# A change to a kernel

A Trainium2 kernel in raw Bass. Each change is traced through the code before it is run; then its result is given, and at the end why.

## The inputs

The reference program's inputs, by name, type and shape:

~~~text
x: float32 [128, 128, 256]
ctx_1024: float32 [128, 128, 256]
mask_1x1xSxS2_ik0: int32 [1, 1, 128, 128]
g_xattn: float32 [1]
g_ffn: float32 [1]
L0_xattn_Wv: float32 [256, 256]
L0_xattn_bv: float32 [256]
L0_xattn_Wk: float32 [256, 256]
L0_xattn_bk: float32 [256]
L0_xattn_Wq: float32 [256, 256]
L0_xattn_bq: float32 [256]
L0_xattn_Wo: float32 [256, 256]
L0_xattn_bo: float32 [256]
L0_ffn_weight: float32 [256, 256]
L0_ffn_aux_weight1: float32 [256, 256]
L0_ffn_aux_weight2: float32 [256, 256]
L0_ffn_bias: float32 [256]
~~~

## The kernel

This version passes the check below. Parts that the changes do not touch are left out, as marked.

~~~python
from contextlib import ExitStack
import concourse.bass as bass
from concourse import mybir
F32 = mybir.dt.float32
F32R = mybir.dt.float32r
BF16 = mybir.dt.bfloat16
I32 = mybir.dt.int32
ACT = mybir.ActivationFunctionType
ALU = mybir.AluOpType
AX = mybir.AxisListType
P = 128
E = 256
KT = E // P
H = 16
D = E // H
G = 4
ROWS = 2 * D
SLOTS = H // G
PAIR = 2
TOK = PAIR * P
X_RING = 8
Y_RING = 4
V_RING = 3
EPS = 1e-5
FAR = 2.0 ** 100
def gated_xattn_block(nc, x, ctx, mask, g_xattn, g_ffn, Wv, bv, Wk, bk, Wq, bq, Wo, bo,
                      W1, W2, W3, b_ffn, out):
    NP = x.shape[0] // PAIR
    NB = NP * PAIR
    END = NP - 6
# ... lines 31 to 33 left out
    with ExitStack() as stack:
        def sb(name, shape, dt=F32):
            return stack.enter_context(nc.sbuf_tensor(name, shape, dt))
        def psum(name, shape):
            return stack.enter_context(nc.psum_tensor(name, shape, F32))
        def sem(name):
            return stack.enter_context(nc.semaphore(name))
# ... lines 41 to 54 left out
        ones_row = sb("ones_row", [1, P])
        c_eps, c_minus_half = sb("c_eps", [P, 2 * PAIR]), sb("c_minus_half", [P, 2 * PAIR])
        gates, tgates = sb("gates", [P, 2]), sb("tgates", [P, 2])
        x_in = [sb(f"x_in{i}", [P, PAIR, E]) for i in range(X_RING)]
# ... lines 59 to 76 left out
        ln_t = sb("ln_t", [P, 5, 2 * PAIR])
        ln_v = sb("ln_v", [P, 5, PAIR])
        a_recip = sb("a_recip", [P, PAIR, SLOTS, G])
        wT_s, w23_s, w123_s, wo_g = y[1], y[2], y[3], yn
        scratch_a = nc.dram_tensor("scratch_a", [2, P, KT * TOK], F32, kind="Internal").ap()
        scratch_r = nc.dram_tensor("scratch_r", [2 * G, KT * TOK], F32, kind="Internal").ap()
        scratch_y = nc.dram_tensor("scratch_y", [PAIR, P, E], F32, kind="Internal").ap()
        scratch_m = nc.dram_tensor("scratch_m", [2, 2 * H, P], F32, kind="Internal").ap()
# ... lines 85 to 87 left out
        Q_EARLY = 5
        BANK = {"cT": 1, "xT": 0, "k": 0, "q": 0, "v": 1, "yT": 2, "o": 2, "f": 2}
        def bank(name, p):
            if p == 0 and name == "xT":
                return ps_m[2]
            if p < Q_EARLY and name == "q":
                return ps_m[1]
            if p > Q_EARLY and name == "xT":
                return ps_m[2]
            if p < END and name == "f":
                return ps_m[0]
            if p == 0 and name == "v":
                return ps_x[:].rearrange("p s q -> p (s q)")
            if p >= NP - 4 and name == "o" or p == NP - 1 and name == "yT":
                return ps_m[1]
            if p >= NP - 5 and name == "yT" or p == NP - 1 and name == "f":
                return ps_m[0]
            return ps_m[BANK[name]]
        x_landed = [sem(f"x_landed{i}") for i in range(X_RING)]
        ctx_landed = [sem(f"ctx_landed{i}") for i in range(2)]
        y_stored = [sem(f"y_stored{i}") for i in range(Y_RING)]
        wk_landed, wq_landed, wv_landed, qk_bias_landed, mask_landed, gates_landed = (sem(n) for n in (
            "wk_landed", "wq_landed", "wv_landed", "qk_bias_landed", "mask_landed", "gates_landed"))
        ffn_landed, out_landed, bf_landed = sem("ffn_landed"), sem("out_landed"), sem("bf_landed")
        sa_landed, a_landed, den_landed, r_landed, wide_landed = (sem(n) for n in (
            "sa_landed", "a_landed", "den_landed", "r_landed", "wide_landed"))
        consts_ready, zeros_ready, ones_ready, spreads_ready, scales_ready, biases_ready = (sem(n) for n in (
            "consts_ready", "zeros_ready", "ones_ready", "spreads_ready", "scales_ready", "biases_ready"))
        w_high, wk_ready, wq_ready, wv_ready, far_ready, far_turned, farT_ready = (sem(n) for n in (
            "w_high", "wk_ready", "wq_ready", "wv_ready", "far_ready", "far_turned", "farT_ready"))
        product_done, product_kept, gates_ready, out_weight, bias_done, bo_ready, out_high, wo_ready, wf_ready, bv_ready = (
            sem(n) for n in ("product_done", "product_kept", "gates_ready", "out_weight", "bias_done", "bo_ready", "out_high",
                             "wo_ready", "wf_ready", "bv_ready"))
        (ctx_turned, cT_high, cT_ready, xT_done, xT_high, xT_ready, yT_done, yT_high, yT_ready, k_done, k_ready, q_done,
         q_ready, v_done, v_ready, o_done, y_ready, f_done, f_kept, f_biased, th_ready, th_gated, res_ready, stat1_ready,
         stat2_ready, recip_ready, a_norm_ready, aT_high, aT_ready, x_biased) = (sem(n) for n in (
             "ctx_turned", "cT_high", "cT_ready", "xT_done", "xT_high", "xT_ready", "yT_done", "yT_high", "yT_ready", "k_done",
             "k_ready", "q_done", "q_ready", "v_done", "v_ready", "o_done", "y_ready", "f_done", "f_kept", "f_biased", "th_ready",
             "th_gated", "res_ready", "stat1_ready", "stat2_ready", "recip_ready", "a_norm_ready", "aT_high", "aT_ready",
             "x_biased"))
        xn_ready, yn_ready = sem("xn_ready"), sem("yn_ready")
        a_turned, a_inverted, a_divided, a_turned_back = sem("a_turned"), sem("a_inverted"), sem("a_divided"), sem("a_turned_back")
        (s_done, max_ready, max_turned, t_done, t_masked, probs_ready, pv_done, a_ready) = (sem(n) for n in (
            "s_done", "max_ready", "max_turned", "t_done", "t_masked", "probs_ready", "pv_done", "a_ready"))
        yn_stored, y_blocks_landed, y_turned = sem("yn_stored"), sem("y_blocks_landed"), sem("y_turned")
        max_stored = [sem(f"max_stored{i}") for i in range(2)]
        max_landed = [sem(f"max_landed{i}") for i in range(2)]
        ln_step, ln_v_step, x_step, y_step = sem("ln_step"), sem("ln_v_step"), sem("x_step"), sem("y_step")
        IDENT = 2
        RSTD = 8
        block = stack.enter_context(nc.Block())
        def wait(eng, semaphore, value):
            if value > 0:
                eng.wait_ge(semaphore, value)
        def is_pair(p):
            return 0 <= p < NP
        def is_batch(i):
            return 0 <= i < NB
        def yn_of(p):
            return ctx_in[0] if p == NP - 1 else yn
        def yT_of(p):
            return xT if p == NP - 1 else yT
        def th_of(p):
            return xn if p == NP - 1 else th
        FIRST_TURNED = NB - 4
        def turned_a(i):
            if i < NB - 2:
                return ps_m[0][:]
            return ps_s[:, i - NB + 3].rearrange("p s q -> p (s q)")
        def divided_a(p):
            return ctx_T[p - NP + 2][:].rearrange("p k t -> p (k t)").rearrange("p (n e) -> p n e", n=PAIR)
        def turned_back_a(p):
            return ps_s[:, 0 if p == NP - 2 else 3].rearrange("p s q -> p (s q)")
        def aT_of(p):
            return cT if p == NP - 2 else aT
        def flat(a):
            return a.rearrange("p a b -> p (a b)")
        def heads_of(slot):
            return [(j, (slot // 2) * 2 * G + 2 * j + slot % 2) for j in range(G)]
        @block.sync
        def _(sp):
            def load_weight(dst, src, landed):
                sp.dma_start(dst[:], src.rearrange("(k p) n -> p k n", p=P)).then_inc(landed, 16)
            def load_column(dst, src, landed):
                sp.dma_start(dst[:], src.rearrange("(k p) -> p k", p=P), allow_slow_non_contiguous=True).then_inc(landed, 16)
            def load_x(p):
                wait(sp, y_ready, p - X_RING + 1)
                sp.dma_start(x_in[p % X_RING][:], x_v[:, p]).then_inc(x_landed[p % X_RING], 16)
            def load_ctx(p):
                wait(sp, ctx_turned, p - 1)
                if p == 0:
                    sp.dma_start(ctx_in[0][:], ctx_v[:, 0]).then_inc(ctx_landed[0], 16)
                    return
                for a in range(G):
                    rows = slice(a * 32, (a + 1) * 32)
                    sp.dma_start(ctx_in[p % 2][rows].rearrange("c n (b e) -> c (n b) e", e=64),
                                 ctx[PAIR * p:PAIR * (p + 1), :, a * 64:(a + 1) * 64].rearrange("n (b c) e -> c (n b) e", c=32)
                                 ).then_inc(ctx_landed[p % 2], 16)
# ... lines 186 to 200 left out
            def wo_rows(src, m):
                return src.rearrange("(m j a d) n -> m a j d n", m=KT, a=2, d=D)[m]
# ... lines 203 to 215 left out
            def write_reciprocals(p):
                sp.wait_ge(recip_ready, p + 1)
                wait(sp, wide_landed, 16 * p)
                sp.dma_start(scratch_r, den_r[:]).then_inc(r_landed, 16)
            def read_wide(p):
                sp.wait_ge(r_landed, 16 * (p + 1))
                wait(sp, a_norm_ready, p)
                sp.dma_start(den_wide[:], scratch_r.unsqueeze(1).to_broadcast([2 * G, D, KT * TOK])).then_inc(wide_landed, 16)
            def write_a(p):
                sp.wait_ge(a_ready, 2 * p + 2)
                wait(sp, a_landed, 16 * p)
                sp.dma_start(scratch_a.rearrange("a r c -> r a c"),
                             a_den[p % 2][:].rearrange("p a m n q -> p a (m n q)")).then_inc(sa_landed, 16)
            def read_den(p):
                sp.wait_ge(a_ready, 2 * p + 2)
                wait(sp, recip_ready, p)
                for a in range(2):
                    sp.dma_start(den[a * 64:(a + 1) * 64], a_den[p % 2][D::ROWS, a].rearrange("j m n q -> j (m n q)")).then_inc(den_landed, 16)
            def read_a(p):
                sp.wait_ge(sa_landed, 16 * (p + 1))
                wait(sp, a_norm_ready, p)
                rows = scratch_a.rearrange("a (j r) c -> (a j) r c", j=G)
                sp.dma_start(a_rows[:], rows[:, 0:D, :]).then_inc(a_landed, 16)
            def write_max(i):
                sp.wait_ge(max_turned, i + 1)
                sp.dma_start(scratch_m[i % 2].rearrange("h (g q) -> g h q", g=G), max_T[i % 2][:]).then_inc(max_stored[i % 2], 16)
            def read_max(i):
                sp.wait_ge(max_stored[i % 2], 16 * (i // 2 + 1))
                heads = scratch_m[i % 2][0:H].rearrange("(j m a) q -> a j m q", j=G, a=2)
                for a in range(2):
                    slots = q_aug[i // 2 % 2][D * (1 - a)::ROWS, i % 2].rearrange("p (m a) q -> p a m q", a=2)
                    sp.dma_start(slots[:, a], heads[a]).then_inc(max_landed[i % 2], 16)
            def write_y(p):
                sp.wait_ge(yn_ready, PAIR * (p + 1))
                wait(sp, y_blocks_landed, 16 * G * p)
                sp.dma_start(scratch_y.rearrange("n s e -> s n e"), yn[:]).then_inc(yn_stored, 16)
            def read_y(p):
                sp.wait_ge(yn_stored, 16 * (p + 1))
                wait(sp, y_turned, p)
                for a in range(G):
                    sp.dma_start(y_blocks[a * 32:(a + 1) * 32].rearrange("c n (b e) -> c (n b) e", e=64),
                                 scratch_y[:, :, a * 64:(a + 1) * 64].rearrange("n (b c) e -> c (n b) e", c=32)
                                 ).then_inc(y_blocks_landed, 16)
            def store(p):
                sp.wait_ge(res_ready, p + 1)
                sp.dma_start(out_v[:, p], y[p % Y_RING][:]).then_inc(y_stored[p % Y_RING], 16)
            load_first()
            load_later()
            for t in range(NP):
# ... lines 265 to 285 left out
                if is_pair(t - 2):
                    read_wide(t - 2)
            y3, y2, y1, last = NP - 4, NP - 3, NP - 2, NP - 1
            store(NP - 7)
            store(NP - 6)
            store(NP - 5)
            store(y3)
            store(y2)
            store(y1)
            store(last)
            for i in range(Y_RING):
                sp.wait_ge(y_stored[i], 16 * (NP // Y_RING))
        @block.gpsimd
        def _(pool):
            for tile, value in ((c_eps, EPS), (c_minus_half, -0.5)):
                nc.gpsimd.memset(tile[:], value)
            nc.gpsimd.memset(ident[:], 0.0).then_inc(consts_ready, 1)
            pool.wait_ge(consts_ready, 1)
            nc.gpsimd.affine_select(out=ident[:], in_=ident[:], compare_op=ALU.not_equal, fill=1.0, base=0,
                                    pattern=[[-1, P]], channel_multiplier=1).then_inc(consts_ready, 1)
            def rstd(run):
                vp, r, a, b, nm = (ln_t[:, j, :] for j in range(5))
                moments = stat2[run % 2][:].rearrange("p a b z -> p (a b) z")
                mean, var = moments[:, :, 0], moments[:, :, 1]
                nc.gpsimd.tensor_tensor(vp, var, c_eps[:], ALU.add).then_inc(ln_step, 1)
                pool.wait_ge(ln_step, RSTD * run + 1)
                nc.gpsimd.tensor_tensor(r, vp, c_minus_half[:], ALU.pow).then_inc(ln_step, 1)
                pool.wait_ge(ln_step, RSTD * run + 2)
                nc.gpsimd.tensor_tensor(a, r, r, ALU.mult).then_inc(ln_step, 1)
                pool.wait_ge(ln_step, RSTD * run + 3)
                nc.gpsimd.tensor_tensor(b, a, vp, ALU.mult).then_inc(ln_step, 1)
                pool.wait_ge(ln_step, RSTD * run + 4)
                nc.gpsimd.tensor_scalar(a, b, -0.5, 1.5, ALU.mult, ALU.add).then_inc(ln_step, 1)
                pool.wait_ge(ln_step, RSTD * run + 5)
                nc.gpsimd.tensor_tensor(r, r, a, ALU.mult).then_inc(ln_step, 1)
                pool.wait_ge(ln_step, RSTD * run + 6)
                nc.gpsimd.tensor_tensor(a, mean, r, ALU.mult).then_inc(ln_step, 1)
                pool.wait_ge(ln_step, RSTD * run + 7)
                nc.gpsimd.tensor_scalar(nm, a, -1.0, None, ALU.mult).then_inc(ln_step, 1)
                pool.wait_ge(ln_step, RSTD * run + 8)
            def normalise(which, dst, src, ready):
                for i in range(PAIR):
                    j = which * PAIR + i
                    nc.gpsimd.tensor_scalar(dst[:, i, :], src[:, i, :], ln_t[:, 1, j:j + 1], ln_t[:, 4, j:j + 1],
                                            ALU.mult, ALU.add).then_inc(ready, 1)
            def normalise_x(p):
                wait(pool, xT_done, p)
                pool.wait_ge(x_landed[p % X_RING], 16 * (p // X_RING + 1))
                normalise(0, xn, x_in[p % X_RING], xn_ready)
            def normalise_y(p):
                if p <= END + 1:
                    wait(pool, yn_stored, 16 * p)
                else:
                    pool.wait_ge(yT_done, p - 1 - END)
                pool.wait_ge(y_ready, p + 1)
                normalise(1, yn, y[p % Y_RING], yn_ready)
            def add_out_bias(p):
                if p == 0:
                    pool.wait_ge(bo_ready, 1)
                pool.wait_ge(xn_ready, PAIR * (p + 1))
                tile = x_in[p % X_RING][:]
                nc.gpsimd.tensor_tensor(tile, tile, bo_wide[:].unsqueeze(1).to_broadcast([P, PAIR, E]), ALU.add).then_inc(x_biased, 1)
            def low_of_ctx(p):
                pool.wait_ge(cT_high, p + 1)
                nc.gpsimd.tensor_tensor(flat(cT[:, 1]), flat(ctx_T[p % 2][:]), flat(cT[:, 0]), ALU.subtract).then_inc(cT_ready, 1)
            def divide_a(p):
                pool.wait_ge(a_landed, 16 * (p + 1))
                pool.wait_ge(wide_landed, 16 * (p + 1))
                wait(pool, aT_ready, p)
                nc.gpsimd.tensor_tensor(a_norm[:], a_rows[:], den_wide[:], ALU.mult).then_inc(a_norm_ready, 1)
            def low_of_a(p):
                pool.wait_ge(aT_high, p + 1)
                wait(pool, o_done, p)
                nc.gpsimd.tensor_tensor(flat(aT[:, 1]), a_norm[:], flat(aT[:, 0]), ALU.subtract).then_inc(aT_ready, 1)
            def add_ffn_bias(p):
                if p == 0:
                    pool.wait_ge(bf_landed, 16)
                pool.wait_ge(f_kept, p + 1)
                nc.gpsimd.tensor_tensor(th[:], th[:], bf_wide[:].unsqueeze(1).to_broadcast([P, PAIR, E]), ALU.add).then_inc(f_biased, 1)
            def finish(p):
                pool.wait_ge(th_gated, p + 1)
                tile = flat(y[p % Y_RING][:])
                nc.gpsimd.tensor_tensor(tile, tile, flat(th[:]), ALU.add).then_inc(res_ready, 1)
            nc.gpsimd.memset(neg_max[:], 0.0).then_inc(zeros_ready, 1)
            pool.wait_ge(stat1_ready, 1)
            rstd(0)
            normalise_x(0)
            nc.gpsimd.memset(ones_row[:], 1.0).then_inc(ones_ready, 1)
            nc.gpsimd.memset(v_ones[0][:].rearrange("p a b c -> p (a b c)"), 1.0).then_inc(ones_ready, 1)
            pool.wait_ge(stat1_ready, 2)
            rstd(1)
            normalise_x(1)
            for i in range(1, V_RING):
                nc.gpsimd.memset(v_ones[i][:].rearrange("p a b c -> p (a b c)"), 1.0).then_inc(ones_ready, 1)
            for t in range(NP):
                if t > 0 and is_pair(t + 1):
                    low_of_ctx(t + 1)
                if is_pair(t - 6):
                    add_ffn_bias(t - 6)
                if is_pair(t - 3):
                    divide_a(t - 3)
                if is_pair(t - 6):
                    finish(t - 6)
                if t == NP - 1:
                    for p in range(t - 2, NP):
                        add_out_bias(p)
                if is_pair(t + 2):
                    pool.wait_ge(stat1_ready, t + 3)
                if is_pair(t - 4):
                    pool.wait_ge(stat2_ready, t - 3)
                rstd(t + 2)
                if is_pair(t + 2):
                    normalise_x(t + 2)
                if is_pair(t - 4):
                    normalise_y(t - 4)
                if is_pair(t - 3):
                    low_of_a(t - 3)
                if is_pair(t - 2) and t < NP - 1:
                    add_out_bias(t - 2)
            for p in range(NP - 4, NP - 1):
                pool.wait_ge(stat2_ready, p + 1)
                rstd(p + 6)
                normalise_y(p)
            pool.wait_ge(ln_v_step, 1)
            nc.gpsimd.tensor_tensor(ln_v[:, 1, :], ln_v[:, 0, :], c_minus_half[:, 0:PAIR], ALU.pow).then_inc(ln_v_step, 1)
        @block.tensor
        def _(pe):
            PARTS = ((0, 0), (0, 1), (1, 0))
            TERMS = [(k, a, b) for k in range(KT) for a, b in PARTS]
            def transposes(dst, src):
                for k in range(KT):
                    for b in range(PAIR):
                        last = nc.tensor.transpose(dst[:, k * TOK + b * P:k * TOK + (b + 1) * P], src[:, b, k * P:(k + 1) * P], ident[:])
                return last
            def project_T(dst, w, src):
                for m in range(KT):
                    for n, (k, a, b) in enumerate(TERMS):
                        last = nc.tensor.matmul(dst[:, m * TOK:(m + 1) * TOK], w[:, a, k, m * P:(m + 1) * P], src[:, b, k, :],
                                                start=(n == 0), stop=(n == len(TERMS) - 1))
                return last
            def project(dst, src, w):
                for i in range(PAIR):
                    for n, (k, a, b) in enumerate(TERMS):
                        last = nc.tensor.matmul(dst[:, i * E:(i + 1) * E], src[:, a, k, i * P:(i + 1) * P], w[:, b, k, :],
                                                start=(n == 0), stop=(n == len(TERMS) - 1))
                return last
            def turn_first_ctx():
                pe.wait_ge(ctx_landed[0], 16)
                for k in range(KT):
                    for b in range(PAIR):
                        last = nc.tensor.transpose(bank("cT", 0)[:, k * TOK + b * P:k * TOK + (b + 1) * P],
                                                   ctx_in[0][:, b, k::KT], ident[:])
                last.then_inc(ctx_turned, 1)
            def turn_x(p):
                if p <= Q_EARLY:
                    wait(pe, k_ready, p)
                else:
                    pe.wait_ge(y_ready, p - 5)
                pe.wait_ge(xn_ready, PAIR * (p + 1))
                transposes(bank("xT", p), xn).then_inc(xT_done, 1)
            def turn_a(i):
                p, n = i // 2, i % 2
                pe.wait_ge(a_ready, i + 1)
                if i == FIRST_TURNED:
                    pe.wait_ge(k_ready, NP)
                    pe.wait_ge(f_kept, END)
                elif i == FIRST_TURNED + 1:
                    pe.wait_ge(a_divided, 1)
                else:
                    pe.wait_ge(t_masked, NB)
                for slot in range(SLOTS):
                    last = nc.tensor.transpose(turned_a(i)[:, slot * P:(slot + 1) * P], a_den[p % 2][:, slot % 2, slot // 2, n, :], ident[:])
                last.then_inc(a_turned, 1)
            def turn_a_back(p):
                pe.wait_ge(t_masked, NB)
                pe.wait_ge(a_divided, PAIR * (p - NP + 3))
                transposes(turned_back_a(p), divided_a(p)).then_inc(a_turned_back, 1)
            def turn_y(p):
                pe.wait_ge(k_ready, NP)
                if p == NP - 5:
                    pe.wait_ge(a_divided, 2)
                wait(pe, yT_ready, p if p < NP - 1 else 0)
                pe.wait_ge(yn_ready, PAIR * (p + 1))
                for k in range(KT):
                    for b in range(PAIR):
                        last = nc.tensor.transpose(bank("yT", p)[:, k * TOK + b * P:k * TOK + (b + 1) * P],
                                                   yn_of(p)[:, b, k::KT], ident[:])
                last.then_inc(yT_done, 1)
            def make_k(p):
                if p == 0:
                    pe.wait_ge(wk_ready, 1)
                if p > 0:
                    pe.wait_ge(xT_ready, p + 1)
                if p >= Q_EARLY:
                    pe.wait_ge(q_ready, p + 1)
                pe.wait_ge(cT_ready, p + 1)
                project_T(bank("k", p), wk_s, cT).then_inc(k_done, 1)
            def make_q(p):
                if p == 0:
                    pe.wait_ge(wq_ready, 1)
                if p == 1:
                    pe.wait_ge(q_ready, 1)
                if 1 < p < Q_EARLY:
                    pe.wait_ge(v_ready, p)
                if p >= Q_EARLY:
                    wait(pe, f_kept, p - 6)
                pe.wait_ge(xT_ready, p + 1)
                project_T(bank("q", p), wq_s, xT).then_inc(q_done, 1)
            def make_v(p, part):
                if p == 0:
                    pe.wait_ge(wv_ready, 1)
                    pe.wait_ge(cT_ready, 1)
                if 0 < p < Q_EARLY:
                    pe.wait_ge(q_ready, p + 1)
                if p >= Q_EARLY:
                    pe.wait_ge(v_ready, p)
                    pe.wait_ge(cT_ready, p + 1)
                dst = bank("v", p)
                products = [(i, n) for i in range(PAIR) for n in range(len(TERMS))]
                first = 9 if p < Q_EARLY else 7
                for i, n in products[:first] if part == 0 else products[first:]:
                    k, a, b = TERMS[n]
                    last = nc.tensor.matmul(dst[:, i * E:(i + 1) * E], cT[:, a, k, i * P:(i + 1) * P], wv_s[:, b, k, :],
                                            start=(n == 0), stop=(n == len(TERMS) - 1))
                if part == 1:
                    last.then_inc(v_done, 1)
            def make_o(p):
                if p == 0:
                    pe.wait_ge(wo_ready, 1)
                if p < END + 2:
                    if p + 5 > Q_EARLY:
                        pe.wait_ge(xT_ready, min(p + 6, NP))
                else:
                    pe.wait_ge(v_ready, NP)
                    if p > END + 2:
                        pe.wait_ge(y_ready, p)
                pe.wait_ge(aT_ready, p + 1)
                project(bank("o", p), aT_of(p), wo_s).then_inc(o_done, 1)
            def make_f(p):
                if p == 0:
                    pe.wait_ge(wf_ready, 1)
                if p < END:
                    pe.wait_ge(k_ready, p + 7)
                elif p == END:
                    pe.wait_ge(y_ready, p + 2)
                elif p < NP - 1:
                    pe.wait_ge(f_biased, p)
                pe.wait_ge(yT_ready, p + 1)
                project(bank("f", p), yT_of(p), wf_s).then_inc(f_done, 1)
# ... lines 535 to 553 left out
            def scores_T(i):
                p, n = i // 2, i % 2
                pe.wait_ge(max_landed[i % 2], 32 * (i // 2 + 1))
                if i < NB - 1:
                    pe.wait_ge(max_ready, i + 2)
                else:
                    pe.wait_ge(t_masked, i)
                for s in range(SLOTS):
# ... lines 562 to 566 left out
            def weigh_values(i):
                p, n = i // 2, i % 2
                pe.wait_ge(v_ready, p + 1)
                pe.wait_ge(probs_ready, i + 1)
                wait(pe, a_ready, i)
                for s in range(SLOTS):
                    for j, h in heads_of(s):
                        last = nc.tensor.matmul(ps_x[j * ROWS:(j + 1) * ROWS, s, :], v_ones[p % V_RING][:, n, h, :],
                                                probs[i % 2][:, j, s, :], start=True, stop=True, tile_position=(0, j * ROWS))
                last.then_inc(pv_done, 1)
            def turn_weight(w):
                for k in range(KT):
                    for j in range(KT):
                        last = nc.tensor.transpose(ps_m[2][:, j * E + k * P:j * E + (k + 1) * P], w[:, k, j * P:(j + 1) * P], ident[:])
                last.then_inc(product_done, 1)
            def multiply(w_T, rhs, rows):
                for m in range(KT):
                    for k in range(KT):
                        last = nc.tensor.matmul(ps_m[2][:, m * E:(m + 1) * E], w_T[:, k, rows[m]], rhs[:, k, :],
                                                start=(k == 0), stop=(k == KT - 1))
                last.then_inc(product_done, 1)
# ... lines 588 to 622 left out
            for t in range(NP):
                for half in range(2):
# ... lines 625 to 629 left out
                    if half == 0:
                        if is_pair(t - 4):
                            make_o(t - 4)
                        if t + 1 < Q_EARLY:
                            make_q(t + 1)
                    else:
                        if t == NP - 1:
                            weigh_values(i - 2)
                        if t + 1 < Q_EARLY:
                            make_v(t + 1, 0)
                        elif is_pair(t + 1):
                            make_k(t + 1)
                    if is_batch(i - 1):
                        scores_T(i - 1)
                    if half == 0:
                        if t + 1 < Q_EARLY:
                            make_k(t + 1)
                        elif is_pair(t + 1):
                            make_q(t + 1)
                            make_v(t + 1, 0)
                    else:
                        if t == NP - 1:
                            turn_a(FIRST_TURNED)
                        if is_pair(t + 1):
                            make_v(t + 1, 1)
                        if is_pair(t + 2):
                            turn_x(t + 2)
                        if is_pair(t - 5):
                            make_f(t - 5)
                    product(i)
            y4, y3, y2, y1, last = (NP - n for n in range(5, 0, -1))
            scores_T(NB - 1)
            turn_a(NB - 3)
            weigh_values(NB - 2)
            make_o(y3)
            turn_a(NB - 2)
            turn_y(y4)
            weigh_values(NB - 1)
            turn_a_back(y1)
            make_o(y2)
            turn_a(NB - 1)
            make_f(y4)
            make_o(y1)
            turn_y(y3)
            turn_a_back(last)
            make_f(y3)
            turn_y(y2)
            make_o(last)
            make_f(y2)
            turn_y(y1)
            turn_y(last)
            make_f(y1)
            make_f(last)
        @block.scalar
        def _(act):
            def high(dst, src, done, count, ready):
                act.wait_ge(done, count)
                nc.scalar.activation(flat(dst[:, 0]), src, ACT.Copy).then_inc(ready, 1)
            def high_of_ctx(p):
                wait(act, k_done, p)
                wait(act, v_done, p)
                high(cT, flat(ctx_T[p % 2][:]) if p > 0 else bank("cT", 0)[:], ctx_turned, p + 1, cT_high)
            def high_of_x(p):
                wait(act, q_done, p)
                high(xT, bank("xT", p)[:], xT_done, p + 1, xT_high)
            def high_of_y(p):
                wait(act, f_done, p if p < NP - 1 else 0)
                if p <= END:
                    high(yT, flat(y_T[:]), y_turned, p + 1, yT_high)
                else:
                    high(yT_of(p), bank("yT", p)[:], yT_done, p - END, yT_high)
            def high_of_a(p):
                if p < NP - 2:
                    wait(act, o_done, p)
                    high(aT, a_norm[:], a_norm_ready, p + 1, aT_high)
                elif p == NP - 2:
                    act.wait_ge(k_done, NP)
                    act.wait_ge(v_done, NP)
                    high(cT, turned_back_a(p), a_turned_back, 1, aT_high)
                else:
                    act.wait_ge(o_done, p - 1)
                    high(aT, turned_back_a(p), a_turned_back, 2, aT_high)
            def spread(dst, src, scale, bias, ready):
                for m in range(KT):
                    for a in range(2):
                        last = nc.scalar.activation(dst[:, :, 2 * m + a, :], src[:, m * TOK:(m + 1) * TOK].rearrange("p (n q) -> p n q", q=P),
                                                    ACT.Identity, bias=bias[:, m, a:a + 1], scale=scale[:, a:a + 1])
                last.then_inc(ready, 1)
            def spread_k(p):
                act.wait_ge(k_done, p + 1)
                wait(act, t_done, 2 * (p - 1))
                spread(k_aug[p % 2], bank("k", p), parity, k_bias, k_ready)
            def spread_q(p):
                act.wait_ge(q_done, p + 1)
                wait(act, t_done, 2 * (p - 1))
                spread(q_aug[p % 2], bank("q", p), q_scale, q_bias, q_ready)
            def keep_v(p):
                if p < V_RING:
                    act.wait_ge(ones_ready, p + 2)
                act.wait_ge(v_done, p + 1)
                wait(act, pv_done, 2 * (p - V_RING + 1))
                nc.scalar.activation(v_ones[p % V_RING][:].rearrange("p n h c -> p (n h) c")[:, :, 0:D],
                                     bank("v", p)[:].rearrange("p (g d) -> p g d", d=D), ACT.Copy).then_inc(v_ready, 1)
            def exponents(i):
                act.wait_ge(t_masked, i + 1)
                tile = probs[i % 2][:].rearrange("p j s q -> p (j s q)")
                nc.scalar.activation(tile, tile, ACT.Exp).then_inc(probs_ready, 1)
            def keep_a(i):
                p, n = i // 2, i % 2
                act.wait_ge(pv_done, i + 1)
                wait(act, sa_landed, 16 * (p - 1))
                wait(act, den_landed, 32 * (p - 1))
                nc.scalar.activation(a_den[p % 2][:, :, :, n, :].rearrange("p a m q -> p m a q"),
                                     ps_x[:].rearrange("p (m a) q -> p m a q", a=2), ACT.Copy).then_inc(a_ready, 1)
            def keep_f(p):
                act.wait_ge(f_done, p + 1)
                wait(act, res_ready, p)
                nc.scalar.activation(flat(th[:]), bank("f", p)[:], ACT.Copy).then_inc(f_kept, 1)
            def tanh(p):
                act.wait_ge(f_biased, p + 1)
                nc.scalar.activation(flat(th_of(p)[:]), flat(th_of(p)[:]), ACT.Tanh).then_inc(th_ready, 1)
            def gate(p):
                act.wait_ge(th_ready, p + 1)
                nc.scalar.activation(flat(th[:]), flat(th[:]), ACT.Copy, scale=tgates[:, 1:2]).then_inc(th_gated, 1)
            def load_rows(dst, src, landed):
                nc.scalar.dma_start(dst[:], src.rearrange("(p k) n -> p k n", k=KT)).then_inc(landed, 16)
            def split(dst, src, landed):
                act.wait_ge(landed, 16)
                nc.scalar.activation(flat(dst[:, 0]), flat(src[:]), ACT.Copy).then_inc(w_high, 1)
# ... lines 759 to 772 left out
            for t in range(NP):
# ... lines 774 to 807 left out
                if t == 2:
                    act.wait_ge(out_weight, 1)
                    for dst, src in ((wo_s, wo_g), (wf_s, w123_s)):
                        nc.scalar.activation(flat(dst[:, 0]), flat(src[:]), ACT.Copy).then_inc(out_high, 1)
            y4, y3, y2, y1, last = (NP - n for n in range(5, 0, -1))
            exponents(NB - 2)
            keep_a(NB - 2)
            exponents(NB - 1)
            tanh(END)
            high_of_a(y2)
            high_of_y(y4)
            keep_a(NB - 1)
            high_of_a(y1)
            tanh(y4)
            high_of_a(last)
            high_of_y(y3)
            high_of_y(y2)
            tanh(y3)
            high_of_y(y1)
            tanh(y2)
            high_of_y(last)
            tanh(y1)
            tanh(last)
        @block.vector
        def _(dve):
            def setup_spreads():
                dve.wait_ge(consts_ready, IDENT)
                nc.vector.tensor_reduce(parity[:], ident[:].rearrange("p (j a d) -> p a j d", j=G, a=2), AX.XY, ALU.add)
                columns = ident[:].rearrange("p (j c) -> p c j", j=G)
                nc.vector.tensor_reduce(ident_sum[:], columns, AX.X, ALU.add)
                for m in range(KT):
                    for a in range(2):
                        last = nc.vector.tensor_reduce(one_row[:, m, a:a + 1], columns[:, D * (1 - a), :], AX.X, ALU.add)
                last.then_inc(spreads_ready, 1)
            def setup_biases():
                dve.wait_ge(spreads_ready, 1)
                nc.vector.tensor_copy(ident_4[:], ident_sum[:])
                dve.wait_ge(qk_bias_landed, 16 * 2)
                nc.vector.tensor_scalar(q_scale[:], parity[:], float(D) ** -0.5, None, ALU.mult).then_inc(scales_ready, 1)
                wide = [P, KT, 2]
                nc.vector.tensor_tensor(k_bias[:], bk_c[:].unsqueeze(2).to_broadcast(wide), parity[:].unsqueeze(1).to_broadcast(wide),
                                        ALU.mult).then_inc(scales_ready, 1)
                dve.wait_ge(scales_ready, 2)
                nc.vector.tensor_tensor(k_bias[:], k_bias[:], one_row[:], ALU.add)
                nc.vector.tensor_tensor(q_bias[:], bq_c[:].unsqueeze(2).to_broadcast(wide), q_scale[:].unsqueeze(1).to_broadcast(wide),
                                        ALU.mult).then_inc(biases_ready, 1)
            def rest(dst, src, high, count, ready):
                dve.wait_ge(high, count)
                nc.vector.tensor_tensor(flat(dst[:, 1]), flat(src[:]), flat(dst[:, 0]), ALU.subtract).then_inc(ready, 1)
            def setup_mask():
                dve.wait_ge(mask_landed, 16 * (1 + G))
                nc.vector.tensor_scalar(far_4[:].rearrange("p c k -> p (c k)"), mask_4[:].rearrange("p c k -> p (c k)"), 0, -FAR,
                                        ALU.is_equal, ALU.mult)
                nc.vector.tensor_scalar(far[:], mask_i[:], 0, -FAR, ALU.is_equal, ALU.mult).then_inc(far_ready, 1)
            def keep_far():
                dve.wait_ge(far_turned, 1)
                nc.vector.tensor_copy(far_T[:], ps_x[:, 0, :]).then_inc(farT_ready, 1)
            def keep_product(stage):
# ... lines 866 to 872 left out
                if stage == 3:
                    dve.wait_ge(gates_ready, 1)
                    nc.vector.tensor_scalar(flat(wo_g[:]), flat(wo_raw[:]), tgates[:, 0:1], None, ALU.mult).then_inc(out_weight, 1)
                if stage == 4:
                    dve.wait_ge(bias_done, 1)
                    nc.vector.tensor_scalar(bo_wide[:], ps_m[2][:, 0:E], tgates[:, 0:1], None, ALU.mult).then_inc(bo_ready, 1)
            def low(dst, src, high_ready, count, ready):
                dve.wait_ge(high_ready, count)
                nc.vector.tensor_tensor(flat(dst[:, 1]), src, flat(dst[:, 0]), ALU.subtract).then_inc(ready, 1)
            def turn_ctx(p):
                dve.wait_ge(ctx_landed[p % 2], 16 * G * (p // 2) + (16 if p % 2 == 0 else 16 * G))
                wait(dve, cT_ready, p - 1)
                nc.vector.transpose(ctx_T[p % 2][:].rearrange("p k (g c) -> p g k c", c=32),
                                    ctx_in[p % 2][:].rearrange("p n (b r k) -> p (n b) k r", k=KT, r=32)).then_inc(ctx_turned, 1)
            def low_of_ctx(p):
                low(cT, flat(ctx_T[p % 2][:]) if p > 0 else bank("cT", 0)[:], cT_high, p + 1, cT_ready)
            def low_of_x(p):
                low(xT, bank("xT", p)[:], xT_high, p + 1, xT_ready)
            def low_of_y(p):
                low(yT_of(p), flat(y_T[:]) if p <= END else bank("yT", p)[:], yT_high, p + 1, yT_ready)
            def turn_y(p):
                dve.wait_ge(y_blocks_landed, 16 * G * (p + 1))
                wait(dve, yT_ready, p)
                nc.vector.transpose(y_T[:].rearrange("p k (g c) -> p g k c", c=32),
                                    y_blocks[:].rearrange("p n (b r k) -> p (n b) k r", k=KT, r=32)).then_inc(y_turned, 1)
            def stats_of_x(p, i):
                dve.wait_ge(x_landed[p % X_RING], 16 * (p // X_RING + 1))
                wait(dve, stat1_ready, p - 1)
                nc.vector.bn_stats(stat6[:, p % 2, i, :], x_in[p % X_RING][:, i, :]).then_inc(x_step, 1)
            def moments_of_x(p):
                dve.wait_ge(x_step, PAIR * (p + 1))
                wait(dve, ln_step, RSTD * (p - 1))
                for i in range(PAIR):
                    last = nc.vector.bn_aggr(stat2[p % 2][:, 0, i, :], stat6[:, p % 2, i, :])
                last.then_inc(stat1_ready, 1)
            def maxima(i):
                dve.wait_ge(s_done, i + 1)
                wait(dve, max_turned, i)
                nc.vector.tensor_reduce(neg_max[:, 0:H].rearrange("p (j c) -> p j c", j=G), ps_s[:], AX.X, ALU.max,
                                        negate=True).then_inc(max_ready, 1)
            def turn_max(i):
                dve.wait_ge(max_ready, i + 1)
                wait(dve, max_stored[i % 2], 16 * (i // 2))
                nc.vector.transpose(max_T[i % 2][:], neg_max[:]).then_inc(max_turned, 1)
            def mask_transposed(i):
                dve.wait_ge(t_done, i + 1)
                wait(dve, pv_done, i - 1)
                nc.vector.tensor_tensor(probs[i % 2][:].rearrange("p j s q -> p (j s) q"),
                                        ps_s[:].rearrange("p j s q -> p (j s) q"),
                                        far_T[:].unsqueeze(1).to_broadcast([P, G * SLOTS, P]), ALU.add).then_inc(t_masked, 1)
            def add_residual(p):
                dve.wait_ge(o_done, p + 1)
                dve.wait_ge(x_biased, p + 1)
                wait(dve, y_stored[p % Y_RING], 16 * (p // Y_RING))
                nc.vector.tensor_tensor(flat(y[p % Y_RING][:]), bank("o", p)[:], flat(x_in[p % X_RING][:]), ALU.add).then_inc(y_ready, 1)
            def stats_of_y(p, i):
                dve.wait_ge(y_ready, p + 1)
                wait(dve, stat2_ready, p)
                nc.vector.bn_stats(stat6[:, 2, i, :], y[p % Y_RING][:, i, :]).then_inc(y_step, 1)
            def moments_of_y(p):
                dve.wait_ge(y_step, PAIR * (p + 1))
                wait(dve, ln_step, RSTD * (p + 5))
                for i in range(PAIR):
                    last = nc.vector.bn_aggr(stat2[p % 2][:, 1, i, :], stat6[:, 2, i, :])
                last.then_inc(stat2_ready, 1)
            def reciprocals(p):
                dve.wait_ge(den_landed, 32 * (p + 1))
                wait(dve, r_landed, 16 * p)
                nc.vector.reciprocal(den_r[:], den[:]).then_inc(recip_ready, 1)
            def divide_last_a(p):
                dve.wait_ge(a_landed, 16 * (p + 1))
                dve.wait_ge(wide_landed, 16 * (p + 1))
                dve.wait_ge(aT_ready, p)
                nc.vector.tensor_tensor(a_norm[:], a_rows[:], den_wide[:], ALU.mult).then_inc(a_norm_ready, 1)
            def divide_turned_a(i):
                n, run = i % 2, i - FIRST_TURNED + 1
                dve.wait_ge(a_turned, run)
                dve.wait_ge(cT_ready, NP)
                rows = turned_a(i).rearrange("p (s j c) -> p s j c", j=G, c=ROWS)
                nc.vector.reciprocal(a_recip[:, n], rows[:, :, :, D]).then_inc(a_inverted, 1)
                dve.wait_ge(a_inverted, run)
                nc.vector.tensor_tensor(divided_a(i // 2)[:, n].rearrange("p (s j d) -> p s j d", j=G, d=D), rows[:, :, :, 0:D],
                                        a_recip[:, n].unsqueeze(3).to_broadcast([P, SLOTS, G, D]), ALU.mult).then_inc(a_divided, 1)
            def low_of_last_a(p):
                low(aT_of(p), a_norm[:] if p < NP - 2 else turned_back_a(p), aT_high, p + 1, aT_ready)
            def bias_f(p):
                if p == END:
                    dve.wait_ge(res_ready, p)
                dve.wait_ge(f_done, p + 1)
                if END < p < NP - 1:
                    dve.wait_ge(res_ready, p)
                nc.vector.tensor_tensor(flat(th_of(p)[:]).rearrange("p (a b) -> p a b", a=PAIR), bank("f", p)[:].rearrange("p (a b) -> p a b", a=PAIR),
                                        bf_wide[:].unsqueeze(1).to_broadcast([P, PAIR, E]), ALU.add).then_inc(f_biased, 1)
            def finish_last(p):
                dve.wait_ge(th_ready, p + 1)
                tile = flat(y[p % Y_RING][:])
                nc.vector.scalar_tensor_tensor(tile, flat(th_of(p)[:]), tgates[:, 1:2], tile, ALU.mult, ALU.add).then_inc(res_ready, 1)
            def normalise_last_y(p, meanwhile):
                dve.wait_ge(stat2_ready, p + 1)
                vp, r, a, b, nm = (ln_v[:, j, :] for j in range(5))
                mean, var = stat2[p % 2][:, 1, :, 0], stat2[p % 2][:, 1, :, 1]
                nc.vector.tensor_tensor(vp, var, c_eps[:, 0:PAIR], ALU.add).then_inc(ln_v_step, 1)
                bias_f(meanwhile)
                dve.wait_ge(ln_v_step, 2)
                nc.vector.tensor_tensor(a, r, r, ALU.mult).then_inc(ln_v_step, 1)
                dve.wait_ge(ln_v_step, 3)
                nc.vector.tensor_tensor(b, a, vp, ALU.mult).then_inc(ln_v_step, 1)
                dve.wait_ge(ln_v_step, 4)
                nc.vector.tensor_scalar(a, b, -0.5, 1.5, ALU.mult, ALU.add).then_inc(ln_v_step, 1)
                dve.wait_ge(ln_v_step, 5)
                nc.vector.tensor_tensor(r, r, a, ALU.mult).then_inc(ln_v_step, 1)
                dve.wait_ge(ln_v_step, 6)
                nc.vector.tensor_tensor(a, mean, r, ALU.mult).then_inc(ln_v_step, 1)
                dve.wait_ge(ln_v_step, 7)
                nc.vector.tensor_scalar(nm, a, -1.0, None, ALU.mult).then_inc(ln_v_step, 1)
                dve.wait_ge(ln_v_step, 8)
                for i in range(PAIR):
                    nc.vector.tensor_scalar(yn_of(p)[:, i, :], y[p % Y_RING][:, i, :], r[:, i:i + 1], nm[:, i:i + 1],
                                            ALU.mult, ALU.add).then_inc(yn_ready, 1)
            for i in range(2):
                nc.vector.memset(stat2[i][:].rearrange("p a b c -> p (a b c)"), 1.0)
            setup_spreads()
            stats_of_x(0, 0)
            stats_of_x(0, 1)
            moments_of_x(0)
            low_of_ctx(0)
            rest(wk_s, wk_raw, w_high, 1, wk_ready)
            setup_biases()
            rest(wq_s, wq_raw, w_high, 2, wq_ready)
            rest(wv_s, wv_raw, w_high, 3, wv_ready)
            stats_of_x(1, 0)
            stats_of_x(1, 1)
            moments_of_x(1)
            low_of_x(0)
            setup_mask()
            stats_of_x(2, 0)
            stats_of_x(2, 1)
            moments_of_x(2)
            turn_ctx(1)
            low_of_ctx(1)
            low_of_x(1)
            keep_far()
            dve.wait_ge(zeros_ready, 1)
            for t in range(NP):
                if t > 0 and is_pair(t + 1):
                    low_of_x(t + 1)
                if is_pair(t + 3):
                    stats_of_x(t + 3, 0)
                    if t >= Q_EARLY:
                        stats_of_x(t + 3, 1)
                if t >= Q_EARLY and is_pair(t + 2):
                    moments_of_x(t + 2)
                if t >= Q_EARLY and is_pair(t + 2):
                    turn_ctx(t + 2)
                if is_batch(2 * t):
                    maxima(2 * t)
                if t < Q_EARLY:
                    turn_ctx(t + 2)
                turn_max(2 * t)
# ... lines 1032 to 1048 left out
                if t < Q_EARLY:
                    stats_of_x(t + 3, 1)
                turn_max(2 * t + 1)
                if is_pair(t - 2):
                    reciprocals(t - 2)
                if is_pair(t - 5):
                    low_of_y(t - 5)
                if t == 3:
                    rest(wf_s, w123_s, out_high, 2, wf_ready)
                if is_batch(2 * t):
                    mask_transposed(2 * t)
                keep_product(2 * t + 1)
            y4, y3, y2, y1, last = (NP - n for n in range(5, 0, -1))
            divide_turned_a(NB - 4)
            mask_transposed(NB - 1)
            divide_turned_a(NB - 3)
            bias_f(END)
            divide_last_a(y2)
            add_residual(y3)
            stats_of_y(y3, 0)
            stats_of_y(y3, 1)
            moments_of_y(y3)
            low_of_last_a(y2)
            divide_turned_a(NB - 2)
            finish_last(END)
            low_of_y(y4)
            low_of_last_a(y1)
            add_residual(y2)
            stats_of_y(y2, 0)
            stats_of_y(y2, 1)
            moments_of_y(y2)
            divide_turned_a(NB - 1)
            bias_f(y4)
            add_residual(y1)
            stats_of_y(y1, 0)
            stats_of_y(y1, 1)
            moments_of_y(y1)
            low_of_last_a(last)
            finish_last(y4)
            low_of_y(y3)
            bias_f(y3)
            low_of_y(y2)
            finish_last(y3)
            add_residual(last)
            stats_of_y(last, 0)
            stats_of_y(last, 1)
            moments_of_y(last)
            normalise_last_y(last, y2)
            low_of_y(y1)
            finish_last(y2)
            low_of_y(last)
            bias_f(y1)
            finish_last(y1)
            bias_f(last)
            finish_last(last)
_INS = ["x", "ctx_1024", "mask_1x1xSxS2_ik0", "g_xattn", "g_ffn", "L0_xattn_Wv", "L0_xattn_bv", "L0_xattn_Wk",
        "L0_xattn_bk", "L0_xattn_Wq", "L0_xattn_bq", "L0_xattn_Wo", "L0_xattn_bo", "L0_ffn_weight",
        "L0_ffn_aux_weight1", "L0_ffn_aux_weight2", "L0_ffn_bias"]
def kernel(**inputs):
    import numpy as np
    import concourse.bacc as bacc
    from concourse.bass_utils import run_bass_kernel_spmd
    nc = bacc.Bacc("TRN2", target_bir_lowering=False, num_devices=1)
    arrays, args = {}, []
    for name in _INS:
        a = np.ascontiguousarray(inputs[name])
        arrays[f"in_{name}"] = a
        args.append(nc.dram_tensor(f"in_{name}", a.shape, mybir.dt.from_np(a.dtype), kind="ExternalInput").ap())
    shape = np.shape(inputs["x"])
    args.append(nc.dram_tensor("out_0", shape, F32, kind="ExternalOutput").ap())
    gated_xattn_block(nc, *args)
    r = run_bass_kernel_spmd(nc, [arrays], core_ids=[0])
    return r.results[0]["out_0"]
~~~

## The check

Each version is built for the chip and then run in the instruction-level simulator with its race detector on. The run must end, and the outputs must be finite and agree with the reference within bounds. A version can fail by a data race, a semaphore race, a deadlock, NaN or inf, wrong values, a read of memory that it has not written, or a refusal by the build. The simulator fills memory that was never written with NaN and refuses most reads of bytes that still belong to an earlier tile.

## Change 1, to the kernel above

~~~diff
--- before.py
+++ after.py
@@ -125,7 +125,7 @@
              "k_ready", "q_done", "q_ready", "v_done", "v_ready", "o_done", "y_ready", "f_done", "f_kept", "f_biased", "th_ready",
              "th_gated", "res_ready", "stat1_ready", "stat2_ready", "recip_ready", "a_norm_ready", "aT_high", "aT_ready",
              "x_biased"))
-        xn_ready, yn_ready = sem("xn_ready"), sem("yn_ready")
+        xn_ready, yn_ready, last_yn_ready = sem("xn_ready"), sem("yn_ready"), sem("last_yn_ready")
         a_turned, a_inverted, a_divided, a_turned_back = sem("a_turned"), sem("a_inverted"), sem("a_divided"), sem("a_turned_back")
         (s_done, max_ready, max_turned, t_done, t_masked, probs_ready, pv_done, a_ready) = (sem(n) for n in (
             "s_done", "max_ready", "max_turned", "t_done", "t_masked", "probs_ready", "pv_done", "a_ready"))
@@ -405,9 +405,10 @@
             for p in range(NP - 4, NP - 1):
                 pool.wait_ge(stat2_ready, p + 1)
                 rstd(p + 6)
+                if p == NP - 2:
+                    pool.wait_ge(ln_v_step, 1)
+                    nc.gpsimd.tensor_tensor(ln_v[:, 1, :], ln_v[:, 0, :], c_minus_half[:, 0:PAIR], ALU.pow).then_inc(ln_v_step, 1)
                 normalise_y(p)
-            pool.wait_ge(ln_v_step, 1)
-            nc.gpsimd.tensor_tensor(ln_v[:, 1, :], ln_v[:, 0, :], c_minus_half[:, 0:PAIR], ALU.pow).then_inc(ln_v_step, 1)
         @block.tensor
         def _(pe):
             PARTS = ((0, 0), (0, 1), (1, 0))
@@ -465,7 +466,10 @@
                 if p == NP - 5:
                     pe.wait_ge(a_divided, 2)
                 wait(pe, yT_ready, p if p < NP - 1 else 0)
-                pe.wait_ge(yn_ready, PAIR * (p + 1))
+                if p < NP - 1:
+                    pe.wait_ge(yn_ready, PAIR * (p + 1))
+                else:
+                    pe.wait_ge(last_yn_ready, PAIR)
                 for k in range(KT):
                     for b in range(PAIR):
                         last = nc.tensor.transpose(bank("yT", p)[:, k * TOK + b * P:k * TOK + (b + 1) * P],
@@ -672,9 +676,9 @@
             make_o(y1)
             turn_y(y3)
             turn_a_back(last)
+            make_o(last)
             make_f(y3)
             turn_y(y2)
-            make_o(last)
             make_f(y2)
             turn_y(y1)
             turn_y(last)
@@ -973,6 +977,7 @@
                 mean, var = stat2[p % 2][:, 1, :, 0], stat2[p % 2][:, 1, :, 1]
                 nc.vector.tensor_tensor(vp, var, c_eps[:, 0:PAIR], ALU.add).then_inc(ln_v_step, 1)
                 bias_f(meanwhile)
+                low_of_y(meanwhile + 1)
                 dve.wait_ge(ln_v_step, 2)
                 nc.vector.tensor_tensor(a, r, r, ALU.mult).then_inc(ln_v_step, 1)
                 dve.wait_ge(ln_v_step, 3)
@@ -988,7 +993,7 @@
                 dve.wait_ge(ln_v_step, 8)
                 for i in range(PAIR):
                     nc.vector.tensor_scalar(yn_of(p)[:, i, :], y[p % Y_RING][:, i, :], r[:, i:i + 1], nm[:, i:i + 1],
-                                            ALU.mult, ALU.add).then_inc(yn_ready, 1)
+                                            ALU.mult, ALU.add).then_inc(last_yn_ready, 1)
             for i in range(2):
                 nc.vector.memset(stat2[i][:].rearrange("p a b c -> p (a b c)"), 1.0)
             setup_spreads()
@@ -1086,17 +1091,16 @@
             low_of_last_a(last)
             finish_last(y4)
             low_of_y(y3)
-            bias_f(y3)
-            low_of_y(y2)
-            finish_last(y3)
             add_residual(last)
             stats_of_y(last, 0)
             stats_of_y(last, 1)
             moments_of_y(last)
-            normalise_last_y(last, y2)
+            normalise_last_y(last, y3)
+            finish_last(y3)
             low_of_y(y1)
+            bias_f(y2)
+            low_of_y(last)
             finish_last(y2)
-            low_of_y(last)
             bias_f(y1)
             finish_last(y1)
             bias_f(last)
~~~

### Trace

1. Hunks in order.
 - Declarations: new semaphore `last_yn_ready`.
 - Pool tail: the `ln_v` pow moves from after the loop to the trip p == NP-2, between `rstd(NP+4)` and `normalise_y(NP-2)`. It touches `ln_v_step` and `ln_v`.
 - PE `turn_y`: for p = NP-1 the wait becomes `last_yn_ready >= 2`.
 - PE tail: `make_o(last)` moves ahead of `make_f(y3)` and `turn_y(y2)`. It touches bank ps_m[1], `aT` and `o_done`.
 - `normalise_last_y`: `low_of_y(meanwhile + 1)` is added after `bias_f(meanwhile)`, and the closing increments go to `last_yn_ready`.
 - DVE tail: reordered; `meanwhile` is y3 instead of y2.

 Names: y4=NP-5, y3=NP-4, y2=NP-3, y1=NP-2, last=NP-1, END=NP-6.

2. Semaphore split. `yn_ready` is now incremented only by Pool `normalise_y`, up to 2(NP-1). Remaining printed waits: `write_y` and `turn_y` for p < NP-1, the largest being 2(NP-1) for y1. `last_yn_ready` gets two increments from DVE and is waited at 2. Could last's increments meet y1's wait, now that last may be normalised first? Under the old name they could have; the separate name removes that. One more semaphore on top of roughly a hundred printed ones still fits in the 256 on the core, of which some are reserved.

3. Moved `make_o(last)`. Its waits: p > END+2, so `v_ready >= NP`, `y_ready >= NP-1`, `aT_ready >= NP`. `bank("o", last)` is ps_m[1], last filled by `make_o(y1)` and read by `add_residual(y1)`, whose increment is number NP-1 of `y_ready`. So the bank is free. `aT` is written by `high_of_a(last)` and `low_of_last_a(last)`; the latter waits `aT_high >= NP` and gives `aT_ready` NP. Both parts are therefore covered. On DVE, `add_residual(y1)` and `low_of_last_a(last)` precede everything reordered, so the early position on PE cannot starve. `low_of_last_a(last)` needs `turn_a_back(last)`, which precedes `make_o(last)` on PE.

4. `add_residual(last)`, now before `bias_f(y3)`. It needs `o_done >= NP` (step 3), `x_biased >= NP` (Pool's t == NP-1 trip), and `y_stored[last % 4] >= 16*(last//4)`, i.e. the store of last-4 = y4. `store(y4)` waits `res_ready >= NP-4`, given by `finish_last(y4)`, still two calls earlier on DVE. The slot overwritten is y4's; y3 sits in another slot, so the unfinished residual of y3 is not touched.

5. `stats_of_y(last)` waits `stat2_ready >= NP-1` (y1's moments). `moments_of_y(last)` waits `ln_step >= 8*(NP+4)`, i.e. runs 0..NP+3. Pool executes run NP+3 in the trip p = NP-3, before the moved pow. The overwritten `stat2[last%2]` has the parity of run NP+3; run NP+4 reads the other one. No race there.

6. Does the moved pow cycle? Pool at p = NP-2 waits `ln_v_step >= 1`. DVE's `vp` add needs `stat2_ready >= NP`, hence `add_residual(last)`, `make_o(last)` and run NP+3. PE ahead of `make_o(last)` needs `turn_y(y3)`: `normalise_y(y3)`, in trip NP-4. None of these depends on `normalise_y(y1)`, which now stands behind the pow. With the old PE position `make_o(last)` would stand after `turn_y(y2)`, itself fed by trip NP-3; either way no loop closes. The pow reads `ln_v[:,0]` after the increment, and DVE reads `ln_v[:,1]` after `ln_v_step >= 2`. The pow does not touch `ln_t`, whose last write is waited at the end of `rstd`. The operands are SBUF, as before the move.

7. Inside `normalise_last_y(last, y3)`: `bias_f(y3)` waits `f_done >= NP-3` and `res_ready >= NP-4`. `make_f(y3)` on PE needs `f_biased >= NP-4` (`bias_f(y4)`, earlier) and `yT_ready >= NP-3` (`low_of_y(y3)`, earlier). Next, `low_of_y(y2)` needs `yT_high >= NP-2`: ACT `high_of_y(y2)` waits `f_done >= NP-3` and `yT_done >= 3`. `turn_y(y2)` needs `yT_ready >= NP-3` and `yn_ready >= 2(NP-2)`: Pool `normalise_y(y2)` waits `yT_done >= 2`, from `turn_y(y3)`. That trip precedes the Pool wait of step 6, so it does not hang on DVE. ACT reaches `high_of_y(y2)` after `high_of_y(y3)` with no tanh between. Satisfiable.

8. Is ps_m[0] safe? `turn_y(y1)` refills it after `yT_ready >= NP-2`, i.e. after `low_of_y(y2)`. Buffer `yn` for y1: `normalise_y(y1)` waits `yT_done >= 3`, so y2's transposes have read it. `make_f(y2)` waits `f_biased >= NP-3` and `yT_ready >= NP-2`; both come from the two added calls, in that order.

9. `turn_y(last)` writes ps_m[1], holding o(last). Which wait covers its reader now? `last_yn_ready` 2 comes after `stats_of_y(last)`, which waited `y_ready >= NP`, the completion increment of `add_residual(last)`. The read is finished. It also covers both halves of `ctx_in[0]`.

10. Rest of DVE against ACT. `finish_last(y3)` needs `tanh(y3)`, which needs `f_biased >= NP-3`: given. `low_of_y(y1)` needs `high_of_y(y1)`: `f_done >= NP-2` (`make_f(y2)`) and `yT_done >= 4`. `bias_f(y2)` waits `res_ready >= NP-3`, given by `finish_last(y3)`, before overwriting `th`. `low_of_y(last)` now precedes `finish_last(y2)`; ACT reaches `high_of_y(last)` after `tanh(y2)`, which needs `f_biased >= NP-2`, and `bias_f(y2)` stands before `low_of_y(last)`. Had that been swapped, ACT and DVE would lock; it is not.

11. Tail: `high_of_y(last)` writes `xT`, a separate buffer from `yT`, so y1's operand survives until `make_f(y1)`, which waits `f_biased >= NP-2` and `yT_ready >= NP-1`. `bias_f(y1)` waits `res_ready >= NP-2` from `finish_last(y2)`. `make_f(last)` uses ps_m[0] after `yT_ready >= NP`, past all readers of y1's transposes. `bias_f(last)` writes `xn`, not `th`. The counts of `f_biased`, `res_ready` and `th_ready` remain in pair order.

12. DVE scratch: the calls between the `vp` add and the rest touch `th` and `yT`, not `ln_v`. Its statistics in `stat2[last%2]` are not rewritten. `b` reads `vp` after `ln_v_step >= 3`, and the increments alternate DVE 1, Pool 2, DVE 3 onward, each gated by the previous.

13. Left-out lines (`product`, `scores`, parts of the ACT loop) come before these tails and are not judged. The riskiest new access is `make_o(last)` into ps_m[1], closed by `pe.wait_ge(y_ready, p)`; the riskiest wait is Pool's early `ln_v_step`, closed by step 6. Arithmetic is unchanged. The forecast is a pass.

Verdict before the run: it passes the check (chance of passing: 92 in 100).

### Result

The version passed the check.

## Why change 1 passed

A near version failed with a semaphore race:

~~~text
SemaphoreRace: DVE (I-26389) increments semaphore 182:yn_ready from 126 to 127 and is not ordered after PE (I-19794)'s wait for it >= 126, which can be met by Pool (I-5461) (incremented it to 125), Pool (I-5462) (incremented it to 126) and also by Pool (I-5461) (incremented it to 125) and this update: on hardware the wait may pass after either.
~~~

From that version to this one:

~~~diff
--- before.py
+++ after.py
@@ -126,5 +126,5 @@
              "th_gated", "res_ready", "stat1_ready", "stat2_ready", "recip_ready", "a_norm_ready", "aT_high", "aT_ready",
              "x_biased"))
-        xn_ready, yn_ready = sem("xn_ready"), sem("yn_ready")
+        xn_ready, yn_ready, last_yn_ready = sem("xn_ready"), sem("yn_ready"), sem("last_yn_ready")
         a_turned, a_inverted, a_divided, a_turned_back = sem("a_turned"), sem("a_inverted"), sem("a_divided"), sem("a_turned_back")
         (s_done, max_ready, max_turned, t_done, t_masked, probs_ready, pv_done, a_ready) = (sem(n) for n in (
@@ -467,5 +467,8 @@
                     pe.wait_ge(a_divided, 2)
                 wait(pe, yT_ready, p if p < NP - 1 else 0)
-                pe.wait_ge(yn_ready, PAIR * (p + 1))
+                if p < NP - 1:
+                    pe.wait_ge(yn_ready, PAIR * (p + 1))
+                else:
+                    pe.wait_ge(last_yn_ready, PAIR)
                 for k in range(KT):
                     for b in range(PAIR):
@@ -991,5 +994,5 @@
                 for i in range(PAIR):
                     nc.vector.tensor_scalar(yn_of(p)[:, i, :], y[p % Y_RING][:, i, :], r[:, i:i + 1], nm[:, i:i + 1],
-                                            ALU.mult, ALU.add).then_inc(yn_ready, 1)
+                                            ALU.mult, ALU.add).then_inc(last_yn_ready, 1)
             for i in range(2):
                 nc.vector.memset(stat2[i][:].rearrange("p a b c -> p (a b c)"), 1.0)
~~~

The easiest break is the early normalisation of the last pair. `pool.wait_ge(ln_v_step, 1)` and the pow now stand before `normalise_y(p)` in the trip p = NP-2, so DVE can finish `normalise_last_y` before Pool's last two increments of `yn_ready`.

In the near version DVE still incremented `yn_ready`. PE's wait for 126 is `PAIR * (p + 1)` at p = NP-2, so NP is 64. The message names Pool's 125 and 126 as one way to meet it, and Pool's 125 plus DVE's I-26389 as the other. The second would let PE transpose `yn` with only one of its two halves written.

Here DVE ends in `.then_inc(last_yn_ready, 1)`, and PE waits `pe.wait_ge(last_yn_ready, PAIR)` only for the last pair. Pool alone raises `yn_ready`, so 126 means both halves.

In the passing kernel the shared name was protected by the pow standing after `normalise_y(NP-2)`: DVE's `dve.wait_ge(ln_v_step, 2)` put its increments behind Pool's. The rule, a wait that different increments can meet, comes from the message. A harmful early pass on a chip was not run.

The trace in hindsight. The deciding step is 2: "Under the old name they could have; the separate name removes that" is in substance the near version's race, and its limit of 2(NP-1) is 126. Step 8 is false in "both come from the two added calls": only `low_of_y(meanwhile + 1)` is added; `bias_f(meanwhile)` already stood there, with its argument changed from y2 to y3. The waits given there, `f_biased` NP-3 and `yT_ready` NP-2, recount correctly.

Step 13 names `make_o(last)` and the early `ln_v_step` wait as riskiest, and gives the semaphore split no place. The pass settles for the simulator the deadlock doubts of steps 6, 7 and 10 and the reuse of ps_m[1] in step 9. Left-out lines were set aside, not relied on.

To carry over. When a step that held one engine's increments behind another's is moved earlier, check each semaphore both engines increment: a wait on the first engine's count may now be met by the second's. A separate semaphore for the second engine closes it.
